# A change to a kernel

A Trainium2 kernel in raw Bass. Each change is traced through the code before it is run; then its result is given, and at the end why.

## The inputs

From the reference program:

~~~python
kernel_name = 'mk_xattn_seq_d2_seqx_r4_8c29da'
~~~

The reference program's inputs, by name, type and shape:

~~~text
x: float32 [2, 512, 320]
ctx_768: float32 [2, 1024, 192]
L0_xattn_w_q: float32 [320, 320]
L0_xattn_w_k: float32 [192, 320]
L0_xattn_w_v: float32 [192, 320]
L0_xattn_w_k_dis: float32 [192, 320]
L0_xattn_w_v_dis: float32 [192, 320]
L0_xattn_w_out: float32 [320, 320]
L0_xattn_b_out: float32 [320]
L1_xattn_Wq: float32 [320, 320]
L1_xattn_Wk: float32 [192, 320]
L1_xattn_Wv: float32 [192, 320]
L1_xattn_Wo: float32 [320, 320]
L1_xattn_bo: float32 [320]
~~~

## The kernel

This version passes the check below. Parts that the changes do not touch are left out, as marked.

~~~python
import concourse.bass as bass
import numpy as np
from concourse import mybir
from contextlib import ExitStack
ALU = mybir.AluOpType
ACT = mybir.ActivationFunctionType
# ... lines 7 to 12 stand in the diff
    SK, DC = ctx_768.shape[1:]
    P = 128
    NT = B * SQ // P
    TB = NT // B
    NKT = SK // P
    H0, D0, NS, TOK = 8, 40, 3, 16
    SETS = (0, SK - TOK, TOK)
    KEY0 = NS * TOK
    COL0 = H0 * KEY0
    H1, D1, GH = 20, 16, 4
    GW = GH * D1
    GB = H1 // GH
    NG = B * GB
    CH = [(0, 128), (128, 128), (256, 64)]
    CC = [(0, 128), (128, 64)]
    HC = [(0, 3), (3, 3), (6, 2)]
    NPAIR = [(0, 0), (0, 1), (0, 2), (1, 0), (1, 1), (2, 0)]
    STK = len(NPAIR) * D1
    PB = 3
    BUF = 3
    LEAD = 12
    UNITS = GH * TB * 2
    MAX_BANK = [[0, 1, 0], [1, 0, 7, 1], [0, 7, 1, 0, 7], [1, 0, 7, 1], [0, 7, 1, 0], [1, 0, 1], [0, 1, 7, 0, 1], [7, 0, 1, 7]]
    PLACE = [sum(len(m) for m in MAX_BANK[:kt]) for kt in range(NKT)]
# ... lines 37 to 41 left out
        FREED_BY.append(next(d for d in range(1, UNITS + 1) if BANK_AT[at - d] == BANK_AT[at]))
    TAIL_BANK = (0, 1, 3, 4)
    k_parts = nc.dram_tensor("k_parts", [3, B * DM, SK], BF16, kind="Internal").ap()
    q_parts = nc.dram_tensor("q_parts", [3, B * DM, SQ], BF16, kind="Internal").ap()
# ... lines 46 to 59 stand in the diff
        wq0 = sb("wq0", [P, 3, DM])
        wk0 = sb("wk0", [P, 2, DM])
        wv0 = sb("wv0", [P, 2, DM])
# ... lines 63 to 71 stand in the diff
        mask_k = sb("mask_k", [P, 3 * KEY0])
        mask_v = sb("mask_v", [P, 3 * KEY0])
        U = sb("U", [P, B, 3, DM])
        d0 = sb("d0", [P, 2, COL0])
        max0 = sb("max0", [P, 2, H0 * NS])
        sum0 = sb("sum0", [P, 2, H0 * NS])
# ... lines 78 to 96 stand in the diff
        neg = sb("neg", [P, TB * GH])
        neg_r = sb("neg_r", [P, TB * GH])
        one = sb("one", [P, TB * GH])
        neg_p = sb("neg_p", [P, 3, GH, TB], BF16)
        mT = sb("mT", [3 * GH, SQ], BF16)
        oT = sb("oT", [P, 2, 3, P])
        ps = ctx.enter_context(nc.psum_tensor("ps", [P, 8, 512], F32))
        x_in = [sem(f"x_in{b}") for b in range(B)]
        c_in = [sem(f"c_in{b}") for b in range(B)]
        wq0_in, wkv0_in, wout0_in = sem("wq0_in"), sem("wkv0_in"), sem("wout0_in")
        wq1_in, wk1_in, wv1_in, wo1_in, bias_in = sem("wq1_in"), sem("wk1_in"), sem("wv1_in"), sem("wo1_in"), sem("bias_in")
        id_step, id_ready, mask_step, mask_ready = sem("id_step"), sem("id_ready"), sem("mask_step"), sem("mask_ready")
        zero_ready, ones_ready = sem("zero_ready"), sem("ones_ready")
        xT_mm, xT_copied = sem("xT_mm"), sem("xT_copied")
        cT_mm, cT_copied = sem("cT_mm"), sem("cT_copied")
        q0_mm, q0_copied = sem("q0_mm"), sem("q0_copied")
        tok_copied = sem("tok_copied")
        kv0_mm, k0bd_made, v0bd_made = sem("kv0_mm"), sem("k0bd_made"), sem("v0bd_made")
        u_mm, u_copied = sem("u_mm"), sem("u_copied")
        s0_mm, max0_done, sub0_done = sem("s0_mm"), sem("max0_done"), sem("sub0_done")
        exp0_done, sum0_done, rec0_done, norm0_done = sem("exp0_done"), sem("sum0_done"), sem("rec0_done"), sem("norm0_done")
# ... lines 118 to 144 stand in the diff
        TURN = 2 + next(n for n, (_, units) in enumerate(tail) if (0, UNITS - 1) in units)
        assert TURN < len(tail)
# ... lines 147 to 156 stand in the diff
        def xT_bank(u):
# ... lines 158 to 163 stand in the diff
            return dst, o, o_rec[:, :].rearrange("p (q h) -> p q h", q=TB).unsqueeze(3).to_broadcast([P, TB, GH, D1])
        def load_weight(eng, dst, w, rows, s):
            whole, rest = w.shape[0] // rows, w.shape[0] % rows
            eng.dma_start(dst[0:rows, 0:whole, :], w[0:whole * rows, :].rearrange("(c p) n -> p c n", p=rows)).then_inc(s, 16)
            eng.dma_start(dst[0:rest, whole, :], w[whole * rows:, :]).then_inc(s, 16)
        @block.sync
        def _(sp):
            xv = x.rearrange("b (t p) n -> b p t n", p=P)
            for b in range(B):
                sp.dma_start(xs[:, b * TB:(b + 1) * TB, :], xv[b]).then_inc(x_in[b], 16)
            load_weight(sp, wv0, w_v0, P, wkv0_in)
            load_weight(sp, wvd0, w_vd0, P, wkv0_in)
            load_weight(sp, wout0, w_out0, HC[0][1] * D0, wout0_in)
            for dst, b in ((bias0, b_out0), (bias1, b_o1)):
                sp.dma_start(dst[:, :], b.partition_broadcast(P)).then_inc(bias_in, 16)
            load_weight(sp, wq1, w_q1, P, wq1_in)
            load_weight(sp, wo1, w_o1, P, wo1_in)
            def store(u):
                k = split_no[u]
                sp.wait_ge(lo_done, k + 1)
                r = k % PB
                if u[0] == "q":
# ... lines 186 to 219 stand in the diff
            max_rows(0, 0)
            with sp.Fori(0, NG // BUF) as i:
                for j in range(BUF):
# ... lines 223 to 233 stand in the diff
                sp.dma_start(out.rearrange("b (t p) n -> (b t) p n", p=P)[t], xs[:, t, :]).then_inc(out_done, 16)
            sp.wait_ge(out_done, 16 * NT)
        @block.gpsimd
        def _(pool):
# ... lines 238 to 249 left out
            pool.affine_select(out=mk, in_=mk, compare_op=ALU.is_ge, fill=0.0, base=0,
                               pattern=[[-D0, 3], [0, KEY0]], channel_multiplier=1).then_inc(mask_step, 1)
            pool.wait_ge(mask_step, 2)
            pool.affine_select(out=mk, in_=mk, compare_op=ALU.is_ge, fill=0.0, base=D0 - 1,
                               pattern=[[D0, 3], [0, KEY0]], channel_multiplier=-1).then_inc(mask_step, 1)
            pool.wait_ge(mask_step, 3)
            pool.tensor_scalar(mask_v[:, :], mask_k[:, :], 0.5, None, ALU.mult).then_inc(mask_step, 1)
            pool.wait_ge(mask_step, 4)
            pool.tensor_scalar(mv[:, :, TOK:2 * TOK], mk[:, :, TOK:2 * TOK], 1.0, None, ALU.mult).then_inc(mask_ready, 1)
            pool.memset(v0bd, 0.0).then_inc(zero_ready, 1)
# ... lines 260 to 268 stand in the diff
                pool.wait_ge(xT_mm, 3 * b + 3)
# ... lines 270 to 280 stand in the diff
            for s in range(STEPS):
                if 1 <= s <= NT:
                    t = s - 1
                    pool.wait_ge(rec0_done, t + 1)
                    e = d0[:, t % 2, :].rearrange("p (g k) -> p g k", k=TOK)
                    rb = rec0[:, t % 2, :].unsqueeze(2).to_broadcast([P, H0 * NS, TOK])
                    pool.tensor_tensor(e, e, rb, ALU.mult).then_inc(norm0_done, 1)
                if 4 <= s < NT + 4:
                    t = s - 4
                    pool.wait_ge(x1T_mm, t + 1)
                    pool.tensor_tensor(xs[:, t, :], xs[:, t, :], bias1[:, :], ALU.add).then_inc(x1b_done, 1)
                for u in plan[s]:
# ... lines 293 to 299 stand in the diff
                pool.wait_ge(mT_mm, g)
                pv = [neg_p[:, a, :, :].rearrange("p h q -> p (h q)") for a in range(3)]
                pool.tensor_tensor(pv[0], neg[:, :], one[:, :], ALU.mult).then_inc(neg_step, 1)
                pool.wait_ge(neg_step, g * 3 + 1)
                pool.tensor_tensor(neg_r[:, :], neg[:, :], pv[0], ALU.subtract).then_inc(neg_step, 1)
# ... lines 305 to 307 left out
                pool.tensor_tensor(pv[2], neg_r[:, :], pv[1], ALU.subtract).then_inc(neg_done, 1)
            def divide(g):
                pool.wait_ge(o_rec_done, g + 1)
                pool.tensor_tensor(*outputs_over_sums(g, o_turned[:, :]), ALU.mult).then_inc(o_norm, 1)
            pool.wait_ge(ones_ready, 3)
# ... lines 313 to 319 stand in the diff
                    pool.wait_ge(s_mm, g * 16 + 1)
                    stage_v(g + 1, (j + 1) % BUF)
                    if j > 0:
# ... lines 323 to 327 left out
            divide(NG - 2)
        @block.scalar
        def _(act):
            load_weight(act, wq0, w_q0, P, wq0_in)
            cv = ctx_768.rearrange("b (t p) n -> b p t n", p=P)
            for b in range(B):
                act.dma_start(cs[:, b * NKT:(b + 1) * NKT, :], cv[b]).then_inc(c_in[b], 16)
            load_weight(act, wk0, w_k0, P, wkv0_in)
# ... lines 336 to 354 stand in the diff
                act.copy(U[:, b, k, :], ps[:, 6 + y % 2, 0:DM]).then_inc(u_copied, 1)
            behind = []
            def second_part():
                while behind:
                    k, n = behind.pop()
                    act.wait_ge(rest_done, k + 1)
                    act.copy(parts[0:n, k % PB, 1, :], rest[0:n, k % 2, :]).then_inc(mid_done, 1)
            def take(u, f):
                second_part()
                act.wait_ge(proj_mm, f + 1)
                if u[0] == "v":
                    g0 = u[1] * GB
# ... lines 367 to 376 stand in the diff
                act.wait_ge(mT_mm, g + 1)
                if not isinstance(g, int):
                    act.wait_ge(m_in, g * 16)
                act.copy(mT[:, :], ps[:, bank, :].bitcast(BF16)[0:3 * GH, 0:SQ]).then_inc(turned_read, 1)
            f = 0
            for s in range(STEPS):
                if s < NT:
                    act.wait_ge(sub0_done, s + 1)
                    act.activation(d0[:, s % 2, :], d0[:, s % 2, :], ACT.Exp, scale=float(D0) ** -0.5).then_inc(exp0_done, 1)
                second_part()
                if 2 <= s < NT + 2:
                    t = s - 2
                    act.wait_ge(pT_mm, t + 1)
                    if t >= 2:
                        act.wait_ge(x1_mm, t - 1)
                    act.copy(pT[:, t % 2, :], ps[:, 2, 0:COL0]).then_inc(pT_copied, 1)
# ... lines 393 to 400 stand in the diff
            for n, (u, _) in enumerate(tail):
                take(u, f)
                f += 1
                if n == TURN:
                    mT_copy(0, 2)
            def exp_pair(g, kt, p):
                n = g * 16 + (2 * kt + p)
                act.wait_ge(s_mm, n + 1)
                if kt >= 2:
                    act.wait_ge(pv_mm, g * NKT + (kt - 1))
                act.activation(probs[:, (2 * kt + p) % 4, :, :], ps[:, 2 + 2 * p:4 + 2 * p, :], ACT.Exp,
                               scale=float(D1) ** -0.5).then_inc(exp_done, 1)
            def copy_o(g):
                act.wait_ge(pv_mm, g * NKT + NKT)
                act.copy(o_raw[:, :], ps[:, 6, :]).then_inc(o_copied, 1)
            def copy_turned(g):
                act.wait_ge(oT_mm, g + 1)
                act.copy(o_turned[:, :], ps[:, 7, :]).then_inc(turned_read, 1)
            def copy_final(t):
# ... lines 420 to 422 left out
                bk = 0 if t < TB else 2 + t % 2
                act.copy(oT[:, t % 2, 0:2, :], ps[:, bk, 0:2 * P].rearrange("p (c n) -> p c n", c=2)).then_inc(fT_copied, 1)
                act.copy(oT[0:64, t % 2, 2, :], ps[0:64, bk, 2 * P:3 * P]).then_inc(fT_copied, 1)
            def group(g, j, i, last):
                for kt in range(NKT):
# ... lines 428 to 433 left out
                    if kt < NKT - 1:
# ... lines 435 to 442 left out
                    elif not last:
                        for p in range(2):
                            n = g * 16 + 16 + p
                            act.wait_ge(s_mm, n + 1)
                            act.wait_ge(pv_mm, g * NKT + (NKT - 1))
                            act.activation(probs[:, p, :, :], ps[:, 2 + 2 * p:4 + 2 * p, :], ACT.Exp,
                                           scale=float(D1) ** -0.5).then_inc(exp_done, 1)
# ... lines 450 to 455 left out
            with act.Fori(0, NG // BUF) as i:
                for j in range(BUF):
                    group(i * BUF + j, j, i, False)
            group(NG - 1, 0, None, True)
            copy_o(NG - 1)
            for t in range(TB, NT):
                copy_final(t)
        @block.vector
        def _(dve):
            for u in range(3 * B):
# ... lines 466 to 476 stand in the diff
                if kv:
                    dve.wait_ge(zero_ready, 1)
                for c, (h0, nh) in enumerate(HC):
                    n = nh * D0
                    src = ps[0:n, bank, c * B * KEY0:(c + 1) * B * KEY0].rearrange("p (b k) -> p b k", b=B)
                    dst = v0bd[0:n, c, :, h0 * KEY0:(h0 + nh) * KEY0] if kv else k0bd[0:n, c, :, 0:nh * KEY0]
                    dve.tensor_tensor(dst.rearrange("p b (h k) -> p b h k", h=nh),
                                      src.unsqueeze(2).to_broadcast([n, B, nh, KEY0]),
                                      mask[0:n, 0:nh * KEY0].rearrange("p (h k) -> p h k", h=nh).unsqueeze(1).to_broadcast([n, B, nh, KEY0]),
                                      ALU.mult).then_inc(made, 1)
            def leave_rest(u, f):
# ... lines 488 to 494 stand in the diff
                dve.tensor_tensor(rest[0:n, k % 2, :], ps[0:n, PROJ[f % 3], :], parts[0:n, k % PB, 0, :],
                                  ALU.subtract).then_inc(rest_done, 1)
            def maximum(g, j, u, bank):
                n = g * UNITS + u
                dve.wait_ge(max_mm, n + 1)
                dve.tensor_reduce(mx[:, j, u:u + 1], ps[:, bank, :], AX.X, ALU.max).then_inc(max_done, 1)
# ... lines 501 to 506 left out
            for s in range(STEPS):
                if s < NT:
                    sc = ps[:, s % 2, 0:COL0].rearrange("p (g k) -> p g k", k=TOK)
# ... lines 510 to 514 left out
                    dve.tensor_tensor(d0[:, s % 2, :].rearrange("p (g k) -> p g k", k=TOK), sc,
                                      max0[:, s % 2, :].unsqueeze(2).to_broadcast([P, H0 * NS, TOK]),
                                      ALU.subtract).then_inc(sub0_done, 1)
                if 1 <= s <= NT:
                    t = s - 1
                    dve.wait_ge(exp0_done, t + 1)
                    dve.tensor_reduce(sum0[:, t % 2, :], d0[:, t % 2, :].rearrange("p (g k) -> p g k", k=TOK),
# ... lines 522 to 525 left out
                    dve.reciprocal(rec0[:, t % 2, :], sum0[:, t % 2, :]).then_inc(rec0_done, 1)
                if 3 <= s < NT + 3:
                    t = s - 3
# ... lines 529 to 534 stand in the diff
            def invert_sums(g, o, read):
                dve.wait_ge(*read)
                dve.reciprocal(o_rec[:, :], o.rearrange("p (m c) -> p m c", c=2 * D1)[:, :, D1]).then_inc(o_rec_done, 1)
            def group(g, j, i, last):
                for kt in range(NKT):
# ... lines 540 to 548 left out
                    def maxima():
                        for n, bank in enumerate(MAX_BANK[kt]):
                            maximum(g + ahead - j, ahead % BUF, (PLACE[kt] + n + LEAD) % UNITS, bank)
                    if kt < KT_LEAD or j < BUF - 1:
                        maxima()
                    else:
                        with dve.If(i < NG // BUF - 1):
                            maxima()
                    if kt == KT_LEAD - 1:
                        negate(g + 1, (j + 1) % BUF)
            for u, units in tail:
                leave_rest(u, f)
                f += 1
                for g, m in units:
# ... lines 563 to 565 left out
            with dve.Fori(0, NG // BUF) as i:
                for j in range(BUF):
                    group(i * BUF + j, j, i, False)
            def final(t):
                dve.wait_ge(fin_mm, t + 1)
                dve.wait_ge(x1b_done, t + 1)
                bk = 1 if t < TB else 4 + t % 2
                dve.tensor_tensor(xs[:, t, :], ps[:, bk, 0:DM], xs[:, t, :], ALU.add).then_inc(fin_added, 1)
            group(NG - 1, 0, None, True)
            for t in range(TB):
                final(t)
            g, o = NG - 1, ps[:, 7, :]
            dve.wait_ge(o_norm, g)
            invert_sums(g, o, (oT_mm, NG))
            dve.wait_ge(o_rec_done, NG)
            dve.tensor_tensor(*outputs_over_sums(g, o), ALU.mult).then_inc(o_norm, 1)
            for t in range(TB, NT):
                final(t)
        @block.tensor
        def _(pe):
            def mm_chain(dst, pairs, s=None):
                for n, (l, r) in enumerate(pairs):
                    m = pe.matmul(dst, l, r, start=(n == 0), stop=(n == len(pairs) - 1))
                if s is not None:
                    m.then_inc(s, 1)
                return m
            pe.wait_ge(id_ready, 1)
            def turn_x(b):
                pe.wait_ge(x_in[b], 16)
                for c, (r0, n) in enumerate(CH):
                    u = 3 * b + c
                    if b and c:
                        pe.wait_ge(q0_copied, c)
# ... lines 599 to 626 stand in the diff
                    dst = ps[0:nh * D0, 4 + kv, c * B * KEY0:(c + 1) * B * KEY0].rearrange("p (b s k) -> p b s k", b=B, s=NS)
                    for w, s0, s1 in ((dis, 0, 2), (anat, 2, 3)):
                        m = mm_chain(dst[:, :, s0:s1, :],
                                     [(w[0:n, k, h0 * D0:(h0 + nh) * D0], tokT[0:n, k, :, s0:s1, :]) for k, (_, n) in enumerate(CC)])
# ... lines 631 to 633 left out
            for y in range(3 * B):
# ... lines 635 to 637 left out
                cs_in = [c for c, (h0, nh) in enumerate(HC) if h0 * KEY0 < (k + 1) * P and (h0 + nh) * KEY0 > k * P]
                mm_chain(ps[:, 6 + y % 2, 0:DM],
                         [(v0bd[0:HC[c][1] * D0, c, b, k * P:(k + 1) * P], wout0[0:HC[c][1] * D0, c, :]) for c in cs_in], u_mm)
            pe.wait_ge(q0_copied, 3 * B)
            pe.wait_ge(k0bd_made, 3)
            def evacuated(u):
                if u[0] == "v":
                    pe.wait_ge(v_copied, u[1] * NKT + u[2] + 1)
                else:
# ... lines 647 to 676 stand in the diff
                    if s >= 2:
                        pe.wait_ge(sub0_done, s - 1)
                    for c, (h0, nh) in enumerate(HC):
                        n = nh * D0
                        m = pe.matmul(ps[:, s % 2, h0 * KEY0:(h0 + nh) * KEY0], q0T[0:n, c, s * P:(s + 1) * P],
                                      k0bd[0:n, c, s // TB, 0:nh * KEY0], start=True, stop=True)
                    m.then_inc(s0_mm, 1)
                if 2 <= s < NT + 2:
# ... lines 685 to 691 left out
                if 3 <= s < NT + 3:
# ... lines 693 to 695 left out
                        pe.wait_ge(x1_added, t)
                    mm_chain(ps[:, 3, 0:DM], [(pT[:, t % 2, k * P:(k + 1) * P], U[:, t // TB, k, :]) for k in range(3)], x1_mm)
                if 4 <= s < NT + 4:
# ... lines 699 to 714 stand in the diff
            per_load = 16 * 2 * len(NPAIR)
            def max_scores(j, u, bank):
                h, qt, half = u // (2 * TB), u // 2 % TB, u % 2
                pe.matmul(ps[:, bank, :], QS[0:STK, j, h, qt * P:(qt + 1) * P], KS[0:STK, j, h, half * 512:half * 512 + 512],
                          start=True, stop=True).then_inc(max_mm, 1)
            def neg_rows(g, bank=7):
                pe.wait_ge(neg_done, g + 1)
                for qt in range(TB):
                    m = pe.transpose(ps[:, bank, :].bitcast(BF16)[0:3 * GH, qt * P:(qt + 1) * P], neg_p[:, :, :, qt], ident_b[:, :])
                m.then_inc(mT_mm, 1)
            def scores(g, j, kt, p, n=None):
# ... lines 726 to 728 left out
                for h in (2 * p, 2 * p + 1):
                    m = pe.matmul(ps[:, 2 + h, :], KS[0:STK + 3, j, h, kt * P:(kt + 1) * P], QS[0:STK + 3, j, h, :],
                                  start=True, stop=True)
                m.then_inc(s_mm, 1)
            def values(g, j, kt):
                pe.wait_ge(exp_done, g * 16 + (2 * kt + 2))
                for h in range(GH):
                    m = pe.matmul(ps[2 * D1 * h:2 * D1 * (h + 1), 6, :], VS[:, j, kt, h, :],
                                  probs[:, (2 * kt + h // 2) % 4, h % 2, :], start=(kt == 0), stop=(kt == NKT - 1))
                m.then_inc(pv_mm, 1)
            def turn_o(g):
                pe.wait_ge(o_copied, g)
                if isinstance(g, int) and g == NG:
                    pe.wait_ge(turned_read, 2 * g - 1)
                elif isinstance(g, int):
# ... lines 744 to 747 left out
                for qt in range(TB):
                    m = pe.transpose(ps[:, 7, qt * P:(qt + 1) * P], o_raw[:, qt * P:(qt + 1) * P], ident_f[:, :])
                m.then_inc(oT_mm, 1)
            def final_turn(t):
                b, qt = t // TB, t % TB
                if t < TB:
                    pe.wait_ge(o_norm, GB)
                    if t == 0:
                        pe.wait_ge(max_done, NG * UNITS)
                    else:
                        pe.wait_ge(fT_copied, 2 * t)
                else:
                    pe.wait_ge(o_norm, NG)
                    pe.wait_ge(fT_copied, 2 * (t - 1))
                bk = 0 if t < TB else 2 + t % 2
                for c in range(2):
                    pe.transpose(ps[:, bk, c * P:(c + 1) * P], attn[:, qt, b * GB + 2 * c:b * GB + 2 * c + 2, :].rearrange("p g n -> p (g n)"), ident_f[:, :])
                pe.transpose(ps[0:64, bk, 2 * P:3 * P], attn[:, qt, b * GB + 4, :], ident_f[:, :]).then_inc(fT_mm, 1)
            def final_mm(t):
                pe.wait_ge(fT_copied, 2 * t + 2)
                pe.wait_ge(wo1_in, 32)
                if t < TB:
# ... lines 770 to 773 left out
                bk = 1 if t < TB else 4 + t % 2
                mm_chain(ps[:, bk, 0:DM], [(oT[0:n, t % 2, c, :], wo1[0:n, c, :]) for c, (_, n) in enumerate(CH)], fin_mm)
            def group(g, j, i, last):
                for kt in range(NKT):
                    ahead = j + (2 if kt >= KT_LEAD else 1)
                    gg, jj = g + ahead - j, ahead % BUF
                    def maxima(n0, n1):
                        if last or n0 == n1:
                            return
                        if n0 == 0 and kt in (0, KT_LEAD):
                            pe.wait_ge(stack_in[jj], (i + ahead // BUF + 1) * per_load)
# ... lines 785 to 792 left out
                    def maxima_if(n0, n1):
                        if last or n0 == n1 or kt < KT_LEAD or j < BUF - 1:
                            maxima(n0, n1)
                        else:
                            with pe.If(i < NG // BUF - 1):
                                maxima(n0, n1)
                    maxima_if(0, 2)
                    if kt < NKT - 1:
# ... lines 801 to 806 stand in the diff
                    maxima_if(2, late_from)
                    if kt < NKT - 1:
                        scores(g, j, kt + 1, 1)
                    elif not last:
                        scores(g + 1, (j + 1) % BUF, 0, 1)
                    if kt == 0:
# ... lines 813 to 817 left out
                        pe.wait_ge(v_staged, g + 1)
                    maxima_if(late_from, count)
# ... lines 820 to 828 left out
            pe.wait_ge(sub0_done, NT)
            for n, (u, units) in enumerate(tail):
                project(u, f)
                f += 1
                for g, m in units:
                    if m == 0:
                        pe.wait_ge(stack_in[g], per_load)
                    k = g * UNITS + m
# ... lines 837 to 843 stand in the diff
                if n == TURN:
                    neg_rows(0, 2)
            for u in order[-3:]:
                evacuated(u)
            pe.wait_ge(ones_ready, 3)
# ... lines 849 to 852 left out
            with pe.Fori(0, NG // BUF) as i:
                for j in range(BUF):
                    group(i * BUF + j, j, i, False)
            group(NG - 1, 0, None, True)
            turn_o(NG)
            final_turn(TB)
            for t in range(TB, NT):
                if t + 1 < NT:
# ... lines 861 to 865 left out
def kernel(**inputs):
# ... lines 867 to 872 left out
    for name in _INS:
        a = _np.ascontiguousarray(inputs[name])
        arrays[f"in_{name}_dram"] = a
        args.append(nc.dram_tensor(f"in_{name}_dram", a.shape, _mybir.dt.from_np(a.dtype), kind="ExternalInput").ap())
    for i, (shape, dtype) in enumerate(_OUTS):
        dt = _mybir.dt.from_np(_np.dtype(dtype))
        args.append(nc.dram_tensor(f"out_{i}_dram", shape, dt, kind="ExternalOutput").ap())
# ... lines 880 to 883 left out
~~~

## The check

Each version is built for the chip and then run in the instruction-level simulator with its race detector on. The run must end, and the outputs must be finite and agree with the reference within bounds. A version can fail by a data race, a semaphore race, a deadlock, NaN or inf, wrong values, a read of memory that it has not written, or a refusal by the build. The simulator fills memory that was never written with NaN and refuses most reads of bytes that still belong to an earlier tile. The race detector takes semaphore waits and drains, with what follows from them, as order. Queue order serves between TensorE's matmuls and transposes, except in the row-tile case below; on another engine it does not order a compute instruction's write after an earlier compute instruction's read, whatever the distance. It also counts as data races, when nothing orders them, two engines on one PSUM bank and 32-partition quadrant, reads included; two matmuls from different row tiles of one tiling mode into one bank and quadrant; and two Pool instructions in which different Q7 cores both read or both write the same 16 partitions, the cores being counted from each operand's start partition. A wait on an engine's compute instruction covers its earlier compute instructions. Most reads of SBUF or PSUM bytes last written under another tensor's name are refused, padding included.

## Change 1, to the kernel above

~~~diff
--- before.py
+++ after.py
@@ -7,6 +7,7 @@
 AX = mybir.AxisListType
 F32 = mybir.dt.float32
 BF16 = mybir.dt.bfloat16
+F32R = mybir.dt.float32r
 def two_layer_cross_attention(nc, x, ctx_768, w_q0, w_k0, w_v0, w_kd0, w_vd0, w_out0, b_out0,
                               w_q1, w_k1, w_v1, w_o1, b_o1, out):
     B, SQ, DM = x.shape
@@ -46,14 +47,19 @@
     with ExitStack() as ctx:
         def sb(name, shape, dt=F32):
             return ctx.enter_context(nc.sbuf_tensor(name, shape, dt))
+        def passing(*tensors):
+            with ExitStack() as place:
+                return [place.enter_context(nc.sbuf_tensor(name, shape, F32)) for name, shape in tensors]
         def sem(name):
             return ctx.enter_context(nc.semaphore(name))
         ident_f = sb("ident_f", [P, P])
         ident_b = sb("ident_b", [P, P], BF16)
         xs = sb("xs", [P, NT, DM])
-        cs = sb("cs", [P, B * NKT, DC])
-        attn = cs[:, :, :].rearrange("p t n -> p (t n)")[:, 0:NG * TB * GW].rearrange(
-            "p (q g n) -> p q g n", g=NG, q=TB)
+        (cs,) = passing(("cs", [P, B * NKT, DC]))
+        xTl, wq1l = passing(("xTl", [P, 2, B * SQ]), ("wq1l", [P, 3, DM]))
+        attn = sb("attn", [P, TB, NG, GW])
+        o_raw = sb("o_raw", [P, SQ])
+        (x0T,) = passing(("x0T", [P, 3, B * SQ]))
         xT = sb("xT", [P, 3, B * SQ])
         cT = sb("cT", [P, 2, B * SK])
         tokT = sb("tokT", [P, 2, B, NS, TOK])
@@ -63,9 +69,11 @@
         wkd0 = sb("wkd0", [P, 2, DM])
         wvd0 = sb("wvd0", [P, 2, DM])
         wout0 = sb("wout0", [P, 3, DM])
-        wq1 = sb("wq1", [P, 3, DM])
-        wk1 = sb("wk1", [P, 2, DM])
-        wv1 = sb("wv1", [P, 2, DM])
+        wq1h = sb("wq1h", [P, 3, DM])
+        wk1h = sb("wk1h", [P, 2, DM])
+        wv1h = sb("wv1h", [P, 2, DM])
+        wk1l = sb("wk1l", [P, 2, DM])
+        wv1l = sb("wv1l", [P, 2, DM])
         wo1 = sb("wo1", [P, 3, DM])
         bias0 = sb("bias0", [P, DM])
         bias1 = sb("bias1", [P, DM])
@@ -78,19 +86,22 @@
         rec0 = sb("rec0", [P, 2, H0 * NS])
         parts = sb("parts", [P, PB, 3, 512], BF16)
         rest = sb("rest", [P, 2, 512])
+        _, cTl = passing(("KS_first_buffers", [P, (BUF - 1) * GH * SK // 2]), ("cTl", [P, 1, B * SK]))
         KS = sb("KS", [P, BUF, GH, SK], BF16)
         QS = sb("QS", [P, BUF, GH, SQ], BF16)
         q0T = QS[:, :, :, :].rearrange("p a b c -> p (a b c)").bitcast(F32).rearrange(
             "p (c t) -> p c t", c=3)
         V = sb("V", [P, NG, NKT, GW])
         VS = sb("VS", [P, BUF, NKT, GH, 2 * D1])
+        vs = VS[:, :, :, :, :].rearrange("p a k h d -> p (a k h d)")
+        wk1, wv1 = (vs[:, n * 2 * DM:(n + 1) * 2 * DM].rearrange("p (c n) -> p c n", c=2) for n in range(2))
+        wq1 = vs[:, 4 * DM:7 * DM].rearrange("p (c n) -> p c n", c=3)
         probs = sb("probs", [P, 4, 2, SQ])
         pr = probs[:, :, :, :].rearrange("p a b c -> p (a b c)")
         nk, nv = 3 * B * 3 * KEY0, 3 * B * COL0
         k0bd = pr[:, 0:nk].rearrange("p (c b n) -> p c b n", c=3, b=B)
         v0bd = pr[:, nk:nk + nv].rearrange("p (c b n) -> p c b n", c=3, b=B)
         pT = pr[:, nk + nv:nk + nv + 2 * COL0].rearrange("p (r n) -> p r n", r=2)
-        o_raw = sb("o_raw", [P, SQ])
         o_turned = sb("o_turned", [P, SQ])
         o_rec = sb("o_rec", [P, TB * GH])
         mx = sb("mx", [P, BUF, UNITS])
@@ -118,27 +129,29 @@
         pT_mm, pT_copied = sem("pT_mm"), sem("pT_copied")
         xb_done, x1_mm, x1_added = sem("xb_done"), sem("x1_mm"), sem("x1_added")
         x1T_mm, x1T_copied, x1b_done = sem("x1T_mm"), sem("x1T_copied"), sem("x1b_done")
+        cT_low, x1T_low, w_high, w_low = sem("cT_low"), sem("x1T_low"), sem("w_high"), sem("w_low")
         proj_mm, v_copied = sem("proj_mm"), sem("v_copied")
         hi_done, rest_done, mid_done, lo_done = sem("hi_done"), sem("rest_done"), sem("mid_done"), sem("lo_done")
-        stored = [sem(f"stored{k}") for k in range(16)]
+        stored = [sem(f"stored{k}") for k in range(B * 9)]
         stack_in = [sem(f"stack_in{j}") for j in range(BUF)]
         v_staged, max_mm, max_done = sem("v_staged"), sem("max_mm"), sem("max_done")
         neg_made, neg_step, neg_done, mT_mm, turned_read, m_in = sem("neg_made"), sem("neg_step"), sem("neg_done"), sem("mT_mm"), sem("turned_read"), sem("m_in")
         s_mm, exp_done, pv_mm = sem("s_mm"), sem("exp_done"), sem("pv_mm")
         o_copied, oT_mm, o_rec_done, o_norm = sem("o_copied"), sem("oT_mm"), sem("o_rec_done"), sem("o_norm")
         fT_mm, fT_copied, fin_mm, fin_added, out_done = sem("fT_mm"), sem("fT_copied"), sem("fin_mm"), sem("fin_added"), sem("out_done")
-        k_units = [[("k", b, c, h) for c in (0, 1) for h in range(2)] + [("k", b, 2, 0)] for b in range(B)]
+        k_units = [[("k", b, c, h) for c in range(3) for h in range(2)] for b in range(B)]
         v_units = [[("v", b, t) for t in range(NKT)] for b in range(B)]
         q_units = [[("q", b, c) for c in range(3)] for b in range(B)]
         STEPS = NT + 4
-        k0, v0 = k_units[0], v_units[0]
-        plan = [k0[0:1], k0[1:2], k0[2:3], k0[3:4], k0[4:5], [], [], [], q_units[0], v0[0:2], v0[2:5], v0[5:8]]
+        k0, k1, v0 = k_units[0], k_units[1], v_units[0]
+        plan = [k0[0:2], k0[2:3] + v0[0:1], k0[3:4] + v0[1:2], k0[4:5] + v0[2:3], k0[5:6], v0[3:4], v0[4:5], v0[5:6],
+                q_units[0], v0[6:7] + k1[0:1], v0[7:8] + k1[1:2], k1[2:4]]
         assert len(plan) == STEPS
-        late = k_units[1] + q_units[1] + v_units[1]
+        late = k1[4:] + q_units[1] + v_units[1]
         ahead_units = [(0, u) for u in range(UNITS)] + [(1, u) for u in range(LEAD)]
         tail, done = [], 0
         for n, u in enumerate(late):
-            count = 0 if n == 0 else {"k": 3, "q": 4, "v": 3 if n % 2 else 2}[u[0]]
+            count = 0 if n == 0 else {"k": 2, "q": 4, "v": 4}[u[0]]
             tail.append((u, ahead_units[done:done + count]))
             done += count
         assert done >= len(ahead_units)
@@ -147,10 +160,6 @@
         order = [u for step in plan for u in step] + late
         split_no = {u: k for k, u in enumerate(u for u in order if u[0] != "v")}
         PROJ = (5, 6, 7)
-        def stores_of(u):
-            return 2 if u[0] == "k" and u[2] == 2 else 1
-        def split_rows(u):
-            return CH[u[2]][1] if u[0] == "q" or u[2] < 2 else P
         block = ctx.enter_context(nc.Block())
         def group_index(g):
             return g if isinstance(g, int) else g.with_bounds(min_val=0, max_val=NG - 1)
@@ -158,6 +167,15 @@
             return (u if u < 3 else u + 3) % 4
         def q0_bank(w):
             return (w + 3 if w < 3 else w + 6) % 4
+        split_weights = [(wk1, wk1h, wk1l, 1, wk1_in), (wv1, wv1h, wv1l, 1, wv1_in), (wq1, wq1h, wq1l, 2, wq1_in)]
+        def products(w_cols, wh, wl, x_cols, xh, xl):
+            whole = wh.shape[1] - 1
+            rows = CH[2][1]
+            pairs = []
+            for k in range(whole):
+                pairs += [(wh[:, k, w_cols], xh[:, k, x_cols]), (wh[:, k, w_cols], xl[:, k, x_cols]), (wl[:, k, w_cols], xh[:, k, x_cols])]
+            pairs += [(wh[:, whole, w_cols], xh[:, whole, x_cols]), (wl[0:rows, whole, w_cols], xh[0:rows, whole, x_cols])]
+            return [(a.bitcast(F32R), b.bitcast(F32R)) for a, b in pairs]
         def outputs_over_sums(g, o):
             dst = attn[:, :, bass.ds(group_index(g), 1), :].rearrange("p q o (h d) -> p q (o h) d", d=D1)
             o = o.rearrange("p (m c) -> p m c", c=2 * D1)[:, :, 0:D1].rearrange("p (q h) d -> p q h d", q=TB)
@@ -186,34 +204,36 @@
                     r0, n = CH[u[2]]
                     dst = q_parts[:, u[1] * DM + r0:u[1] * DM + r0 + n, :].rearrange("a r n -> r a n")
                     sp.dma_start(dst, parts[0:n, r, :, :]).then_inc(stored[k], 16)
-                elif u[2] < 2:
+                else:
                     r0, n = CH[u[2]]
                     dst = k_parts[:, u[1] * DM + r0:u[1] * DM + r0 + n, u[3] * 512:u[3] * 512 + 512].rearrange("a r n -> r a n")
                     sp.dma_start(dst, parts[0:n, r, :, :]).then_inc(stored[k], 16)
-                else:
-                    r0, n = CH[2]
-                    for h in range(2):
-                        dst = k_parts[:, u[1] * DM + r0:u[1] * DM + r0 + n, h * 512:h * 512 + 512].rearrange("a r n -> r a n")
-                        sp.dma_start(dst, parts[n * h:n * h + n, r, :, :]).then_inc(stored[k], 16)
-            def load(g, j):
-                for n, (pq, pk) in enumerate(NPAIR):
-                    kv = k_parts[pk, bass.ds(group_index(g) * GW, GW), :].rearrange("(h d) n -> d h n", d=D1)
-                    qv = q_parts[pq, bass.ds(group_index(g) * GW, GW), :].rearrange("(h d) n -> d h n", d=D1)
-                    sp.dma_start(KS[n * D1:n * D1 + D1, j, :, :], kv).then_inc(stack_in[j], 16)
-                    sp.dma_start(QS[n * D1:n * D1 + D1, j, :, :], qv).then_inc(stack_in[j], 16)
-            def scratch_written(b):
-                for u in k_units[b] + q_units[b]:
-                    sp.wait_ge(stored[split_no[u]], 16 * stores_of(u))
-            for u in k_units[0] + q_units[0]:
+            def load(g, j, stack, scratch, parts_of):
+                for n, a in enumerate(parts_of):
+                    v = scratch[a, bass.ds(group_index(g) * GW, GW), :].rearrange("(h d) n -> d h n", d=D1)
+                    sp.dma_start(stack[n * D1:n * D1 + D1, j, :, :], v).then_inc(stack_in[j], 16)
+            def load_k(g, j):
+                load(g, j, KS, k_parts, [pk for _, pk in NPAIR])
+            def load_q(g, j):
+                load(g, j, QS, q_parts, [pq for pq, _ in NPAIR])
+            def scratch_written(units):
+                for u in units:
+                    sp.wait_ge(stored[split_no[u]], 16)
+            for u in k_units[0]:
                 store(u)
-            scratch_written(0)
+            scratch_written(k_units[0])
+            load_k(0, 0)
+            load_k(1, 1)
+            for u in q_units[0]:
+                store(u)
+            scratch_written(q_units[0])
             sp.wait_ge(s0_mm, NT)
-            load(0, 0)
+            load_q(0, 0)
             for n, u in enumerate(k_units[1] + q_units[1]):
                 if n == PB:
-                    load(1, 1)
+                    load_q(1, 1)
                 store(u)
-            scratch_written(1)
+            scratch_written(k_units[1] + q_units[1])
             def max_rows(g, j):
                 sp.wait_ge(turned_read, 2 * g if not isinstance(g, int) or g else 1)
                 sp.dma_start(QS[STK:STK + 3, j, :, :], mT[:, :]).then_inc(m_in, 16)
@@ -223,11 +243,13 @@
                     g = i * BUF + j
                     if j < BUF - 1:
                         sp.wait_ge(s_mm, g * 16 + 1)
-                        load(g + 2, (j + 2) % BUF)
+                        load_k(g + 2, (j + 2) % BUF)
+                        load_q(g + 2, (j + 2) % BUF)
                     else:
                         with sp.If(i < NG // BUF - 1):
                             sp.wait_ge(s_mm, g * 16 + 1)
-                            load(g + 2, (j + 2) % BUF)
+                            load_k(g + 2, (j + 2) % BUF)
+                            load_q(g + 2, (j + 2) % BUF)
                     max_rows(g + 1, (j + 1) % BUF)
             for t in range(NT):
                 sp.wait_ge(fin_added, t + 1)
@@ -260,9 +282,8 @@
             pair_of_ones = float(np.array([0x3F803F80], np.uint32).view(np.float32)[0])
             pool.wait_ge(mask_ready, 1)
             pool.wait_ge(zero_ready, 1)
-            pool.memset(KS[STK:STK + 3, :, :, :].rearrange("p a b c -> p (a b c)").bitcast(F32), pair_of_ones).then_inc(ones_ready, 1)
+            pool.memset(KS[STK:STK + 3, 0:BUF - 1, :, :].rearrange("p a b c -> p (a b c)").bitcast(F32), pair_of_ones).then_inc(ones_ready, 1)
             pool.wait_ge(ones_ready, 1)
-            pool.memset(VS[:, :, :, :, :], 1.0).then_inc(ones_ready, 1)
             pool.memset(one[:, :], 1.0).then_inc(ones_ready, 1)
             for b in range(B):
                 pool.wait_ge(x_in[b], 16)
@@ -270,11 +291,13 @@
                 pool.wait_ge(bias_in, 32)
                 xb = xs[:, b * TB:(b + 1) * TB, :]
                 pool.tensor_tensor(xb, xb, bias0[:, :].unsqueeze(1).to_broadcast([P, TB, DM]), ALU.add).then_inc(xb_done, 1)
+            pool.wait_ge(w_low, 2 * len(split_weights))
+            pool.memset(VS[:, :, :, :, :], 1.0).then_inc(ones_ready, 1)
             def split(u):
                 if u[0] == "v":
                     return
                 k = split_no[u]
-                n = split_rows(u)
+                n = CH[u[2]][1]
                 pool.wait_ge(mid_done, k + 1)
                 pool.tensor_tensor(parts[0:n, k % PB, 2, :], rest[0:n, k % 2, :], parts[0:n, k % PB, 1, :],
                                    ALU.subtract).then_inc(lo_done, 1)
@@ -293,7 +316,6 @@
                     split(u)
             def stage_v(g, j):
                 src = V[:, bass.ds(group_index(g), 1), :, :].rearrange("p o k (h d) -> p (o k) h d", h=GH)
-                pool.wait_ge(v_copied, B * NKT)
                 pool.tensor_copy(VS[:, j, :, :, 0:D1], src).then_inc(v_staged, 1)
             def neg_parts(g):
                 pool.wait_ge(neg_made, g + 1)
@@ -313,7 +335,11 @@
             for u, _ in tail:
                 split(u)
             neg_parts(0)
+            pool.wait_ge(v_copied, B * NKT)
             stage_v(0, 0)
+            pool.wait_ge(v_staged, 1)
+            pool.memset(KS[STK:STK + 3, BUF - 1, :, :].rearrange("p b c -> p (b c)").bitcast(F32), pair_of_ones).then_inc(ones_ready, 1)
+            pool.wait_ge(ones_ready, 4)
             with pool.Fori(0, NG // BUF) as i:
                 for j in range(BUF):
                     g = i * BUF + j
@@ -336,19 +362,32 @@
             load_weight(act, wkd0, w_kd0, P, wkv0_in)
             load_weight(act, wk1, w_k1, P, wk1_in)
             load_weight(act, wv1, w_v1, P, wv1_in)
-            def copy_q0(b):
-                for c in range(3):
+            def copy_q0(b, c0, c1):
+                for c in range(c0, c1):
                     w = 3 * b + c
                     n = HC[c][1] * D0
                     act.wait_ge(q0_mm, w + 1)
                     act.copy(q0T[0:n, c, b * SQ:(b + 1) * SQ], ps[0:n, q0_bank(w), :]).then_inc(q0_copied, 1)
-            copy_q0(0)
-            for v in range(8):
+            def copy_context(v):
                 qd, c = v // 2, v % 2
                 n = CC[c][1]
                 act.wait_ge(cT_mm, v + 1)
-                act.copy(cT[0:n, c, qd * 512:qd * 512 + 512], ps[0:n, 4 + v % 4, :]).then_inc(cT_copied, 1)
-            copy_q0(1)
+                act.copy(cT[0:n, c, qd * 512:qd * 512 + 512].bitcast(F32R), ps[0:n, 4 + v % 4, :]).then_inc(cT_copied, 1)
+            def weight_high(w, high, low, whole, w_in):
+                n = CH[2][1]
+                act.wait_ge(w_in, 32)
+                act.copy(high[:, 0:whole, :].bitcast(F32R), w[:, 0:whole, :]).then_inc(w_high, 1)
+                act.copy(high[0:n, whole, :].bitcast(F32R), w[0:n, whole, :]).then_inc(w_high, 1)
+                act.copy(high[n:2 * n, whole, :].bitcast(F32R), w[0:n, whole, :]).then_inc(w_high, 1)
+            copy_q0(0, 0, 3)
+            for v in range(4):
+                copy_context(v)
+            copy_q0(1, 0, 1)
+            for v in range(4, 8):
+                copy_context(v)
+            for w in split_weights:
+                weight_high(*w)
+            copy_q0(1, 1, 3)
             for y in range(3 * B):
                 b, k = y // 3, y % 3
                 act.wait_ge(u_mm, y + 1)
@@ -367,10 +406,9 @@
                     act.copy(V[:, g0:g0 + GB, u[2], :], ps[:, PROJ[f % 3], 0:DM].rearrange("p (g n) -> p g n", g=GB)).then_inc(v_copied, 1)
                     return
                 k = split_no[u]
-                n = split_rows(u)
+                n = CH[u[2]][1]
                 if k >= PB:
-                    old = [w for w in split_no if split_no[w] == k - PB][0]
-                    act.wait_ge(stored[k - PB], 16 * stores_of(old))
+                    act.wait_ge(stored[k - PB], 16)
                 act.copy(parts[0:n, k % PB, 0, :], ps[0:n, PROJ[f % 3], :]).then_inc(hi_done, 1)
                 behind.append((k, n))
             def mT_copy(g, bank=7):
@@ -393,8 +431,8 @@
                 if 4 <= s < NT + 4:
                     t = s - 4
                     act.wait_ge(x1T_mm, t + 1)
-                    act.copy(xT[:, 0:2, t * P:(t + 1) * P], ps[:, 4, 0:2 * P].rearrange("p (c n) -> p c n", c=2)).then_inc(x1T_copied, 1)
-                    act.copy(xT[0:64, 2, t * P:(t + 1) * P], ps[0:64, 4, 2 * P:3 * P]).then_inc(x1T_copied, 1)
+                    act.copy(xT[:, 0:2, t * P:(t + 1) * P].bitcast(F32R), ps[:, 4, 0:2 * P].rearrange("p (c n) -> p c n", c=2)).then_inc(x1T_copied, 1)
+                    act.copy(xT[0:64, 2, t * P:(t + 1) * P].bitcast(F32R), ps[0:64, 4, 2 * P:3 * P]).then_inc(x1T_copied, 1)
                 for u in plan[s]:
                     take(u, f)
                     f += 1
@@ -466,11 +504,24 @@
                 b, c = u // 3, u % 3
                 n = CH[c][1]
                 dve.wait_ge(xT_mm, u + 1)
-                dve.tensor_copy(xT[0:n, c, b * SQ:(b + 1) * SQ], ps[0:n, xT_bank(u), :]).then_inc(xT_copied, 1)
-            dve.wait_ge(cT_copied, 8)
-            for k, (_, n) in enumerate(CC):
+                dve.tensor_copy(x0T[0:n, c, b * SQ:(b + 1) * SQ], ps[0:n, xT_bank(u), :]).then_inc(xT_copied, 1)
+            for v in range(8):
+                qd, c = v // 2, v % 2
+                n = CC[c][1]
+                b, first = qd // 2, qd % 2 * 512
+                bank = ps[0:n, 4 + v % 4, :]
+                dve.wait_ge(cT_mm, v + 1)
                 for st, t0 in enumerate(SETS):
-                    dve.tensor_copy(tokT[0:n, k, :, st, :], cT[0:n, k, :].rearrange("p (b n) -> p b n", b=B)[:, :, t0:t0 + TOK]).then_inc(tok_copied, 1)
+                    if first <= t0 < first + 512:
+                        dve.tensor_copy(tokT[0:n, c, b, st, :], bank[:, t0 - first:t0 - first + TOK]).then_inc(tok_copied, 1)
+                dve.wait_ge(cT_copied, v + 1)
+                low = cTl[:, 0, qd * 512:qd * 512 + 512] if c == 0 else cT[n:2 * n, 1, qd * 512:qd * 512 + 512]
+                dve.tensor_tensor(low.bitcast(F32R), bank, cT[0:n, c, qd * 512:qd * 512 + 512], ALU.subtract).then_inc(cT_low, 1)
+            for m, (w, high, low, whole, _) in enumerate(split_weights):
+                n = CH[2][1]
+                dve.wait_ge(w_high, 3 * m + 3)
+                dve.tensor_tensor(low[:, 0:whole, :].bitcast(F32R), w[:, 0:whole, :], high[:, 0:whole, :], ALU.subtract).then_inc(w_low, 1)
+                dve.tensor_tensor(low[0:n, whole, :].bitcast(F32R), w[0:n, whole, :], high[0:n, whole, :], ALU.subtract).then_inc(w_low, 1)
             dve.wait_ge(mask_ready, 1)
             for kv, (bank, made, mask) in enumerate(((4, k0bd_made, mask_k), (5, v0bd_made, mask_v))):
                 dve.wait_ge(kv0_mm, kv + 1)
@@ -488,7 +539,7 @@
                 if u[0] == "v":
                     return
                 k = split_no[u]
-                n = split_rows(u)
+                n = CH[u[2]][1]
                 dve.wait_ge(hi_done, k + 1)
                 if k >= 2:
                     dve.wait_ge(lo_done, k - 1)
@@ -529,6 +580,14 @@
                     dve.wait_ge(x1_mm, t + 1)
                     dve.wait_ge(xb_done, t // TB + 1)
                     dve.tensor_tensor(xs[:, t, :], ps[:, 3, 0:DM], xs[:, t, :], ALU.add).then_inc(x1_added, 1)
+                if 4 <= s < NT + 4:
+                    t = s - 4
+                    cols = slice(t * P, (t + 1) * P)
+                    dve.wait_ge(x1T_copied, 2 * t + 2)
+                    dve.tensor_tensor(xTl[:, :, cols].bitcast(F32R), ps[:, 4, 0:2 * P].rearrange("p (c n) -> p c n", c=2),
+                                      xT[:, 0:2, cols], ALU.subtract).then_inc(x1T_low, 1)
+                    dve.tensor_tensor(xT[64:P, 2, cols].bitcast(F32R), ps[0:64, 4, 2 * P:3 * P], xT[0:64, 2, cols],
+                                      ALU.subtract).then_inc(x1T_low, 1)
                 for u in plan[s]:
                     leave_rest(u, f)
                     f += 1
@@ -599,28 +658,34 @@
                     for k in range(TB):
                         m = pe.transpose(ps[0:n, xT_bank(u), k * P:(k + 1) * P], xs[:, b * TB + k, r0:r0 + n], ident_f[:, :])
                     m.then_inc(xT_mm, 1)
-            def queries0(b):
+            def queries0(b, c0, c1):
                 pe.wait_ge(wq0_in, 32)
                 pe.wait_ge(xT_copied, 3 * b + 3)
                 if b:
                     pe.wait_ge(q0_copied, 3)
-                for c, (h0, nh) in enumerate(HC):
+                for c in range(c0, c1):
+                    h0, nh = HC[c]
                     mm_chain(ps[0:nh * D0, q0_bank(3 * b + c), :],
-                             [(wq0[0:n, k, h0 * D0:(h0 + nh) * D0], xT[0:n, k, b * SQ:(b + 1) * SQ]) for k, (_, n) in enumerate(CH)], q0_mm)
+                             [(wq0[0:n, k, h0 * D0:(h0 + nh) * D0], x0T[0:n, k, b * SQ:(b + 1) * SQ]) for k, (_, n) in enumerate(CH)], q0_mm)
             turn_x(0)
-            queries0(0)
+            queries0(0, 0, 3)
             turn_x(1)
-            for v in range(8):
+            def turn_context(v):
                 qd, c = v // 2, v % 2
                 r0, n = CC[c]
                 pe.wait_ge(c_in[qd // 2], 16)
                 if v >= 4:
-                    pe.wait_ge(cT_copied, v - 3)
+                    pe.wait_ge(cT_low, v - 3)
                 for k in range(4):
                     m = pe.transpose(ps[0:n, 4 + v % 4, k * P:(k + 1) * P], cs[:, qd * 4 + k, r0:r0 + n], ident_f[:, :])
                 m.then_inc(cT_mm, 1)
-            queries0(1)
-            pe.wait_ge(tok_copied, 6)
+            for v in range(4):
+                turn_context(v)
+            queries0(1, 0, 1)
+            for v in range(4, 8):
+                turn_context(v)
+            queries0(1, 1, 3)
+            pe.wait_ge(tok_copied, 2 * B * NS)
             pe.wait_ge(wkv0_in, 16 * 8)
             for kv, (dis, anat) in enumerate(((wkd0, wk0), (wvd0, wv0))):
                 for c, (h0, nh) in enumerate(HC):
@@ -647,30 +712,24 @@
                     pe.wait_ge(rest_done, split_no[u] + 1)
             def project(u, f):
                 bank = PROJ[f % 3]
+                pe.wait_ge(w_low, {"k": 2, "v": 4, "q": 6}[u[0]])
+                pe.wait_ge(cT_low, 8)
                 if f >= 3:
                     evacuated(order[f - 3])
                 if u[0] == "k":
                     _, b, c, h = u
                     r0, n = CH[c]
-                    if c < 2:
-                        mm_chain(ps[:, bank, :], [(wk1[0:m, k, r0:r0 + n], cT[0:m, k, b * SK + h * 512:b * SK + h * 512 + 512])
-                                                  for k, (_, m) in enumerate(CC)], proj_mm)
-                    else:
-                        for k, (_, m) in enumerate(CC):
-                            for h in range(2):
-                                mm = pe.matmul(ps[n * h:n * h + n, bank, :], wk1[0:m, k, r0:r0 + n],
-                                               cT[0:m, k, b * SK + h * 512:b * SK + h * 512 + 512], start=(k == 0), stop=(k == 1))
-                        mm.then_inc(proj_mm, 1)
+                    keys = slice(b * SK + h * 512, b * SK + h * 512 + 512)
+                    mm_chain(ps[0:n, bank, :], products(slice(r0, r0 + n), wk1h, wk1l, keys, cT, cTl), proj_mm)
                 elif u[0] == "v":
                     _, b, t = u
-                    mm_chain(ps[:, bank, 0:DM], [(cT[0:m, k, b * SK + t * P:b * SK + (t + 1) * P], wv1[0:m, k, :])
-                                                 for k, (_, m) in enumerate(CC)], proj_mm)
+                    pairs = products(slice(0, DM), wv1h, wv1l, slice(b * SK + t * P, b * SK + (t + 1) * P), cT, cTl)
+                    mm_chain(ps[:, bank, 0:DM], [(x_part, w_part) for w_part, x_part in pairs], proj_mm)
                 else:
                     _, b, c = u
                     r0, n = CH[c]
-                    pe.wait_ge(x1T_copied, 2 * TB * (b + 1))
-                    mm_chain(ps[0:n, bank, :], [(wq1[0:m, k, r0:r0 + n], xT[0:m, k, b * SQ:(b + 1) * SQ])
-                                                for k, (_, m) in enumerate(CH)], proj_mm)
+                    pe.wait_ge(x1T_low, 2 * TB * (b + 1))
+                    mm_chain(ps[0:n, bank, :], products(slice(r0, r0 + n), wq1h, wq1l, slice(b * SQ, (b + 1) * SQ), xT, xTl), proj_mm)
             f = 0
             for s in range(STEPS):
                 if s < NT:
@@ -699,16 +758,12 @@
                     t = s - 4
                     pe.wait_ge(x1_added, t + 1)
                     if t >= 1:
-                        pe.wait_ge(x1T_copied, 2 * t)
+                        pe.wait_ge(x1T_low, 2 * t)
                     for c, (r0, n) in enumerate(CH):
                         m = pe.transpose(ps[0:n, 4, c * P:(c + 1) * P], xs[:, t, r0:r0 + n], ident_f[:, :])
                     m.then_inc(x1T_mm, 1)
                 if s == 0:
-                    pe.wait_ge(wk1_in, 32)
                     pe.wait_ge(u_copied, 3 * B)
-                if s == NT:
-                    pe.wait_ge(wq1_in, 32)
-                    pe.wait_ge(wv1_in, 32)
                 for u in plan[s]:
                     project(u, f)
                     f += 1
@@ -801,6 +856,8 @@
                         scores(g, j, kt + 1, 0)
                     elif not last:
                         pe.wait_ge(m_in, g * 16 + 32)
+                        if j == 1:
+                            pe.wait_ge(ones_ready, 4)
                         scores(g + 1, (j + 1) % BUF, 0, 0)
                     count = len(MAX_BANK[kt])
                     late_from = min(3, count - 1)
@@ -837,7 +894,7 @@
                     if k == TAIL_BANK.index(3):
                         pe.wait_ge(x1_added, NT)
                     if k == TAIL_BANK.index(4):
-                        pe.wait_ge(x1T_copied, 2 * NT)
+                        pe.wait_ge(x1T_low, 2 * NT)
                     if k >= len(TAIL_BANK):
                         pe.wait_ge(max_done, k + 1 - len(TAIL_BANK))
                     max_scores(g, m, TAIL_BANK[k % len(TAIL_BANK)])
~~~

### Trace

1. The hunks, in diff order.
- `F32R` is added, and `passing()` opens tensors and closes them at once, so later tensors take their bytes: `cs`, then `xTl`/`wq1l`, then `attn`/`o_raw`; `x0T` under `xT`.
- `wk1h/wk1l`, `wv1h/wv1l` and `wq1h` are new. `cTl` lies under the third buffer of `KS`. Raw `wk1`, `wv1`, `wq1` become views of `VS`.
- New semaphores are `cT_low`, `x1T_low`, `w_high`, `w_low`, with 18 in `stored`. The k units, plan and tail counts change, and `products` builds the F32R pairs.
- SP has simpler stores, `load_k` and `load_q` split, and an early `load_k(1, 1)`.
- Pool splits the `KS` ones memset, delays the `VS` memset and moves the `v_copied` wait.
- ACT gets `copy_context`, `weight_high` and F32R outputs.
- DVE fills `x0T`, takes `tokT` from PSUM banks 4 to 7, and makes the lows.
- PE interleaves context turns with queries, projects by `products`, and gets new waits.

2. Shapes and space. B=2, SQ=512, SK=1024, DM=320, DC=192, NT=8, NG=10. `cs` is 12288 B. `xTl` 8192 plus `wq1l` 3840 is 12032. `attn` 10240 plus `o_raw` 2048 is 12288. So the first region is 12288 B and `xT` adds 12288. The whole list with identities, xs, cT 16384, weights 35840, KS 24576, QS 12288, V 20480, VS 12288, probs 16384, parts, rest, U and small tensors adds to 209824 B. The limit is about 208 KiB, so it fits by about 3,000 B.

3. Do the overlaid bytes get overwritten while still needed? DVE writes `wq1l` only after `dve.wait_ge(cT_mm, v + 1)` has reached 8, when all transposes of `cs` are done. `x0T` is read by `queries0`, and ACT writes `xT` after `x1T_mm`, a later PE instruction. `attn` and `o_raw` come after `oT_mm` or `pv_mm`, past every projection. Each name is written before it is read, so this overlay holds.

4. `cTl` and `KS`. The placeholder is 4096 floats, 16384 B, so `cTl` occupies the 8192 B of buffer 2. `load_k(2, 2)` waits for `s_mm` 1, after all projections. The ones memset of rows 96 to 98 waits for `v_copied` 16, whose last units are v1. PE waits `ones_ready` 4 when j == 1, just before scores on buffer 2. `ones_ready` counts 1, 2 (`one`), 3 (`VS`), 4 (`KS` buffer 2). Closed.

5. `VS` views end at float 2240 of 3072. The memset waits `w_low` 6. DVE raised each after `w_high` 3m+3, so both readers are finished. Nothing in DVE or ACT up to there needs a Pool signal issued after that wait.

6. Unit counts. The split order is k0 x6, q0 x3, k1 x6, q1 x3, which is 18, and SP stores in the same order. Late is 2+3+8=13 units, with tail counts 0, 2, 4, 4, 4 and then eight of 4, giving 46 places for 44. Unit (0,31) falls at n=9, so `TURN` is 11, below 13. `stack_in[1]` reaches 192 after `load_q(1, 1)`, which follows the third k1 store, while PE asks for it at n=9. No cycle appears.

7. Products. For c=2, `wh[:, whole]` holds the high half twice and `xh[:, whole]` holds high in 0:64 and low in 64:128. The sum is wh·xh + wh·xl, and the last pair adds wl·xh. `cT[64:128, 1]` is written by DVE and `xT[64:128, 2]` likewise. Every operand of these matmuls was written through an F32R bitcast, and outputs start at partition 0. DVE subtracts with one PSUM and one SBUF input at partition 0, or two SBUF inputs both at 0. Nothing illegal shows in the printed lines; how the builder treats F32R beyond this the Trainium skill does not say.

8. Context banks, v=0 (qd 0, c 0, n 128, bank 4). PE raises `cT_mm` to 1. ACT passes `act.wait_ge(cT_mm, v + 1)` and reads `ps[0:n, 4 + v % 4, :]`. DVE passes `dve.wait_ge(cT_mm, v + 1)` and, with first=0 and t0=0 and 16, runs `dve.tensor_copy(tokT[0:n, c, b, st, :], bank[:, t0 - first:t0 - first + TOK])` twice. The line `dve.wait_ge(cT_copied, v + 1)` stands after these copies. Is there any other order between the ACT copy and the DVE copies?

9. ACT before it: `copy_q0(0, 0, 3)` waits `q0_mm`, and `copy_context` waits only `cT_mm`. ACT waits nowhere for `tok_copied`. DVE before it has waited for `xT_mm` only. So the two reads of bank 4, quadrants 0 to 3, have the same predecessor and no edge between them. The Trainium skill's PSUM page states that ScalarE and VectorE on one bank and quadrant collide even when both read; the check counts the same.

10. Other trips. v=1 does the same in bank 5 on partitions 0 to 63. v=2 has first=512 and takes t0=1008, one copy in bank 6. v=4 reuses bank 4 after `cT_low` 1, which orders PE behind both readers, yet the ACT and DVE pair again stands unordered. v=7 in bank 7 is alike. The subtract itself comes after `cT_copied`, so it is ordered; only the token copies are exposed. Before the change the token copies read `cT` in SBUF after `cT_copied` 8.

11. The neighbouring new PSUM reads. The x1T lows wait `x1T_copied` 2t+2 before touching bank 4, and PE waits `x1T_low` 2t before reusing it. `leave_rest` waits `hi_done`. These are ordered.

12. Forecast. Space, overlays, counts and operand forms held up. The unordered ACT and DVE reads of banks 4 to 7 exist on every schedule from v=0, since no semaphore joins them. A race report on a PSUM bank is what should come first; a build refusal over F32R is the smaller alternative.

Verdict before the run: it fails with a data race (chance of passing: 6 in 100).

### Result

The version failed with a data race.

~~~text
PsumBankConflict: PSUM bank conflict (core 0): Activation READ(ps) and the earlier DVE READ(ps) both use PSUM bank 4, partitions 0-31, and nothing orders them: the earlier instruction is DVE instruction #8 and engine Activation is only synchronized with DVE instructions through #3.
Prior Instruction I-1274 : DVE TensorCopy out=[dt.float32@tokT_set+32:[[192, 128], [1, 16]]] in=[dt.float32@ps_set+2064:[[4096, 128], [1, 16]]]  update:S[tok_copied]++1
Current Instruction I-602 : ACT TensorCopy wait:S[cT_mm]>=1 out=[dt.float32r@cT_set:[[4096, 128], [1, 512]]] in=[dt.float32@ps_set+2048:[[4096, 128], [1, 512]]]  update:S[cT_copied]++1
~~~

## Trying a fix

Steps 8 and 9 found it: the message's bank 4 is v=0. DVE instruction #8 is the second token copy, `ps_set+2064` into `tokT_set+32`; ACT's I-602 waits only `cT_mm`>=1. Moving `cT_copied` ahead of the token copies orders every trip and suits the subtract.

~~~diff
--- before.py
+++ after.py
@@ -512,8 +512,8 @@
                 bank = ps[0:n, 4 + v % 4, :]
                 dve.wait_ge(cT_mm, v + 1)
+                dve.wait_ge(cT_copied, v + 1)
                 for st, t0 in enumerate(SETS):
                     if first <= t0 < first + 512:
                         dve.tensor_copy(tokT[0:n, c, b, st, :], bank[:, t0 - first:t0 - first + TOK]).then_inc(tok_copied, 1)
-                dve.wait_ge(cT_copied, v + 1)
                 low = cTl[:, 0, qd * 512:qd * 512 + 512] if c == 0 else cT[n:2 * n, 1, qd * 512:qd * 512 + 512]
                 dve.tensor_tensor(low.bitcast(F32R), bank, cT[0:n, c, qd * 512:qd * 512 + 512], ALU.subtract).then_inc(cT_low, 1)
~~~

Every DVE read of banks 4 to 7 now follows the ACT copy of the same trip, and `cT_low` still holds PE back behind both. ACT needs nothing from the token copies, so no cycle arises; `tok_copied` still reaches 12 at v=7, after the reads of banks 4 and 5. No space changes. The remaining risk is a fault hidden behind this early stop, such as the F32R operands or the new overlays. Chance of passing: 81 in 100.

The patched version passed the check.

The run confirms the cause and that the order closes; the F32R build refusal feared in the forecast did not appear. The patched version was not run on a chip. The patch cures the fault and gives up the overlap of the token copies with ACT's copy of the same trip. "ACT needs nothing from the token copies" is false beyond that trip: from v=4, `copy_context` needs a transpose that waits for `cT_low`, raised after the token copies of trip v-4. Those belong to an earlier trip, so still no cycle arises.

## Why change 1 failed

The deciding rule is that two engines may not use one PSUM bank and 32-partition quadrant unordered, reads included; the check states it, and the Trainium skill's PSUM page agrees. A chip would be harmed too if the reads overlapped: the same page measured ScalarE-read against VectorE-read collisions, with an error status and mostly wrong data. Before change 1 the token copies read `cT` in SBUF, after `cT_copied` 8.

The trace in hindsight. The forecast was right, by the true cause. Steps 8 and 9 decided it, and they hold. Step 7 ties the doubled chunk to c=2, which is false: it is chunk `whole`, 1 for keys and values and 2 for queries, and every projected unit uses it. The patched version keeps the overlays, the F32R operands and the space use. Its pass therefore settles for this check the doubts of steps 2 to 7, F32R build refusal included. It does not settle them for a chip.

To carry over. When an operand moves from SBUF to a PSUM bank and 32-partition quadrant that another engine also accesses, check that semaphore waits order the two accesses, even if both are reads. A shared wait on the producing matmul or transpose does not order them.
